# Four gated cross-attention layers with quantised and mixture-of-experts feed-forward blocks

A Trainium2 kernel in raw Bass, and a series of changes to it. Each change is traced through the code, then its result is given.

The activations stay in `x_sb` as 32 tiles of 128 rows, worked through as 16 items in each of two slots. PE, ACT, DVE and Pool each run their own program over the same schedule: `attention_order`, `ffn_order` and `pair_order` give a prologue, a `Fori` body and an epilogue, so that several items are in flight at different stages. PE does the projections, scores and transposes in `ps`, where `bank(s, n)` gives each slot four of the eight banks; ACT empties banks and applies `Exp`, DVE normalises, builds `qbd`, subtracts row maxima and adds residuals, and Pool lays out context, computes `rstd` and gathers expert rows. SP loads weights and moves expert slots through DRAM. Most stages have one semaphore per slot, and consumers wait for counts such as `IT * l + new + 1`.

## The inputs

The reference program's inputs, by name, type and shape:

~~~text
x: float32 [64, 64, 128]
ctx_1024: float32 [64, 64, 128]
itok_BxS2_0_2047: int32 [64, 64]
mask_BxSxS2_bf1: bool [64, 64, 64]
g_xattn: float32 [4]
g_ffn: float32 [4]
L0_xattn_Wq: float32 [128, 128]
L0_xattn_bq: float32 [128]
L0_xattn_Wk: float32 [128, 128]
L0_xattn_bk: float32 [128]
L0_xattn_Wv: float32 [128, 128]
L0_xattn_bv: float32 [128]
L0_xattn_Wo: float32 [128, 128]
L0_xattn_bo: float32 [128]
L0_ffn_w_gate: int32 [384, 128]
L0_ffn_w_up: int32 [384, 128]
L0_ffn_w_down: int32 [128, 384]
L1_xattn_Wk: float32 [128, 128]
L1_xattn_bk: float32 [128]
L1_xattn_Wq: float32 [128, 128]
L1_xattn_bq: float32 [128]
L1_xattn_Wv: float32 [128, 128]
L1_xattn_bv: float32 [128]
L1_xattn_Wo: float32 [128, 128]
L1_xattn_bo: float32 [128]
L1_ffn_router_w: float32 [128, 8]
L1_ffn_router_b: float32 [8]
L1_ffn_w1: float32 [8, 128, 256]
L1_ffn_w2: float32 [8, 128, 256]
L1_ffn_w3: float32 [8, 256, 128]
L2_xattn_W_q: float32 [128, 128]
L2_xattn_b_q: float32 [128]
L2_xattn_W_k: float32 [128, 128]
L2_xattn_b_k: float32 [128]
L2_xattn_W_v: float32 [128, 128]
L2_xattn_b_v: float32 [128]
L2_xattn_W_o: float32 [128, 128]
L2_xattn_b_o: float32 [128]
L2_ffn_w_fc: float32 [512, 128]
L2_ffn_b_fc: float32 [512]
L2_ffn_w_proj: float32 [128, 512]
L2_ffn_b_proj: float32 [128]
L3_xattn_Wq: float32 [128, 128]
L3_xattn_bq: float32 [128]
L3_xattn_Wk: float32 [128, 128]
L3_xattn_bk: float32 [128]
L3_xattn_Wv: float32 [128, 128]
L3_xattn_bv: float32 [128]
L3_xattn_Wo: float32 [128, 128]
L3_xattn_bo: float32 [128]
L3_ffn_gate_w: float32 [512, 128]
L3_ffn_up_w: float32 [512, 128]
L3_ffn_down_w: float32 [128, 512]
L3_ffn_s_in: float32 [1]
L3_ffn_s_in_down: float32 [1]
~~~

## The kernel

This version passes the check below. Parts that the changes do not touch are left out, as marked.

~~~python
from contextlib import ExitStack
import concourse.bass as bass
from concourse import mybir
F32 = mybir.dt.float32
BF16 = mybir.dt.bfloat16
I32 = mybir.dt.int32
U32 = mybir.dt.uint32
U8 = mybir.dt.uint8
ALU = mybir.AluOpType
ACT = mybir.ActivationFunctionType
AX = mybir.AxisListType
P = 128
B, S, D = 64, 64, 128
T = B * S // P
NS = 2
IT = T // NS
H, HD = 16, 8
RG, NP = 4, 8
VW = HD + 1
SCALE = HD ** -0.5
MASKED = 2.0 ** 100
F0, F0C = 384, 3
E, CAP, EH = 8, 1024, 256
HALF = CAP // 2
SLOTS = E * CAP
F2 = 512
Q32, Q16 = 32, 16
XW, QW = NS * D, NS * (D + F2)
QMAX = 3 * F2
EXPONENT = 0x7F800000
WARM_UP = 16
STAGES = 8
LN_AFTER = {0: 0, 1: 1, 2: 2, 4: 3, 5: 4, 6: 5}
C_ID, C_TRI, C_ONE, C_DUP, C_CAUSAL = 0, 128, 256, 384, 512
C_PAR, C_PAIR, C_REV, C_EPS, C_HALF = 576, 593, 580, 588, 590
C_SIX = 591
C_END = 601
def flamingo(nc, x_d, ctx_d, mask_d, gx_d, gf_d, attn_d, f0_d, moe_d, f2_d, f3_d, const_d, out_d):
    def attention_order(eng, half):
        half(0, 0, 1, 0, None, None, None)
        half(1, 0, 2, 1, 0, None, None)
        half(0, 1, 2, 1, 0, 0, None)
        with eng.Fori(0, IT - 3) as j:
            half(1, j + 1, j + 3, j + 2, j + 1, j, j)
            half(0, j + 2, j + 3, j + 2, j + 1, j + 1, j)
        half(1, IT - 2, None, IT - 1, IT - 2, IT - 3, IT - 3)
        half(0, IT - 1, None, IT - 1, IT - 2, IT - 2, IT - 3)
        half(1, IT - 1, None, None, IT - 1, IT - 2, IT - 2)
        half(0, None, None, None, IT - 1, IT - 1, IT - 2)
        half(1, None, None, None, None, IT - 1, IT - 1)
        half(0, None, None, None, None, None, IT - 1)
    def ffn_order(eng, half):
        half(0, 0, None, None, None, None)
        half(1, 0, 0, None, None, None)
        half(0, 1, 0, 0, None, None)
        half(1, 1, 1, 0, 0, None)
        with eng.Fori(0, IT - 2) as j:
            half(0, j + 2, j + 1, j + 1, j, j)
            half(1, j + 2, j + 2, j + 1, j + 1, j)
        half(0, None, IT - 1, IT - 1, IT - 2, IT - 2)
        half(1, None, None, IT - 1, IT - 1, IT - 2)
        half(0, None, None, None, IT - 1, IT - 1)
        half(1, None, None, None, None, IT - 1)
    def pair_order(eng, step):
        step(0, 0, None, None, None)
        step(1, 1, None, 0, None)
        step(2, 2, 0, 1, None)
        with eng.Fori(0, IT - 3) as j:
            step(j + 3, j + 3, j + 1, j + 2, j)
        step(IT, None, IT - 2, IT - 1, IT - 3)
        step(IT + 1, None, IT - 1, None, IT - 2)
        step(IT + 2, None, None, None, IT - 1)
    with ExitStack() as stack:
        def sb(name, shape, dt=F32):
            return stack.enter_context(nc.sbuf_tensor(name, shape, dt))
        def sem(name):
            return stack.enter_context(nc.semaphore(name))
        def sems(name):
            return [sem(f"{name}{s}") for s in range(NS)]
        slots_d = [nc.dram_tensor(f"slots{k}", [SLOTS, D], F32, kind="Internal").ap() for k in range(2)]
        eo_d = nc.dram_tensor("expert_out", [SLOTS, D], F32, kind="Internal").ap()
# ... lines 82 to 183 left out
        ps = stack.enter_context(nc.psum_tensor("ps", [P, 8, 512], F32))
        def bank(s, n):
            return ps[:, 4 * s + n, :]
        def bank_b(s, n):
            return ps[:, 4 * s + n, :].bitcast(BF16)
        const_in, x_in, ctx_in = sem("const_in"), sem("x_in"), sem("ctx_in")
        attn_in, small_in, w0_in, blk_in, mask_in = (sem(n) for n in ("attn_in", "small_in", "w0_in", "blk_in", "mask_in"))
        dve_prep, pe_prep, act_prep, pool_prep = (sem(n) for n in ("dve_prep", "pe_prep", "act_prep", "pool_prep"))
        ctxT_psum, ctxT_ready = sem("ctxT_psum"), sem("ctxT_ready")
        wt_psum, wt_ready = sem("wt_psum"), sem("wt_ready")
        wq_ready, wamax_ready, prep_step, y_bias_ready = sem("wq_ready"), sem("wamax_ready"), sem("prep_step"), sem("y_bias_ready")
        zero_set, zero_done = sem("zero_set"), sem("zero_done")
        rstd_first = sem("rstd_first")
        wmax_ready, mask_ready = sem("wmax_ready"), sem("mask_ready")
        mv0 = sem("mv0")
        xn_ready, xnT_psum, xnT_ready, y_ready, x_done = (sems(n) for n in ("xn_ready", "xnT_psum", "xnT_ready", "y_ready", "x_done"))
        stats_ready, aggr_ready, mv_ready, rstd_ready = (sems(n) for n in ("stats_ready", "aggr_ready", "mv_ready", "rstd_ready"))
        x_biased = sems("x_biased")
        ctxt_ready, k_psum, kv_ready, q_psum, qbd_ready = (sems(n) for n in ("ctxt_ready", "k_psum", "kv_ready", "q_psum", "qbd_ready"))
        s_psum, rowmax_ready, sm_ready, smT_psum, p_ready = (sems(n) for n in ("s_psum", "rowmax_ready", "sm_ready", "smT_psum", "p_ready"))
        o_psum, rden_ready, o_ready, oT_psum, oT_ready = (sems(n) for n in ("o_psum", "rden_ready", "o_ready", "oT_psum", "oT_ready"))
        gu_psum, gate_ready, h0_ready = (sems(n) for n in ("gu_psum", "gate_ready", "h0_ready"))
        h_psum, hid_ready, hqT_psum, hqT_ready = (sems(n) for n in ("h_psum", "hid_ready", "hqT_psum", "hqT_ready"))
        quant_step, quotients, clip_step, clipped, q_ready = (sems(n) for n in (
            "quant_step", "quotients", "clip_step", "clipped", "q_ready"))
        xn_kept = sem("xn_kept")
        route_step, oh_ready, e_ready, count_psum, rows_ready = (sem(n) for n in (
            "route_step", "oh_ready", "e_ready", "count_psum", "rows_ready"))
        sent = sem("sent")
        ew_in = [sem(f"ew_in{p}") for p in range(2)]
        slots_in, g_ready, gT_psum, gT_ready, uv_psum, us_ready, hm_ready, hT_ready, eo_psum, eo_ready, eo_stored = (
            sems(n) for n in ("slots_in", "g_ready", "gT_psum", "gT_ready", "uv_psum", "us_ready", "hm_ready", "hT_ready",
                              "eo_psum", "eo_ready", "eo_stored"))
        row_ready = sems("row_ready")
# ... lines 218 to 221 left out
        def _(sp):
# ... lines 223 to 227 left out
            for l in range(4):
                for dst, src in zip((wq, wk, wv, wo), attn_d[l][0:4]):
                    sp.dma_start(dst[l][:, :], src).then_inc(attn_in, 16)
                for dst, src in zip((bq, bk, bv), attn_d[l][4:7]):
                    sp.dma_start(dst[l][:, :], src.rearrange("(p a) -> p a", a=1)).then_inc(attn_in, 16)
                sp.dma_start(bo[l][:, :], attn_d[l][7].rearrange("(a n) -> a n", a=1)).then_inc(attn_in, 16)
            for n in range(2):
                sp.dma_start(w_raw[:, n, :, :], f0_d[n].rearrange("(c p) d -> p c d", p=P)).then_inc(w0_in, 16)
            sp.dma_start(w_raw[:, 2, :, :], f0_d[2].rearrange("d (c p) -> d c p", p=P)).then_inc(w0_in, 16)
            for n, src in ((0, f2_d[0]), (2, f3_d[0]), (3, f3_d[1])):
                sp.dma_start(w_blk[:, n, :].rearrange("p (c d) -> p c d", d=D),
                             src.rearrange("(c p) d -> p c d", p=P)).then_inc(blk_in, 16)
            sp.dma_start(w_blk[:, 1, :], f2_d[2]).then_inc(blk_in, 16)
            sp.dma_start(w_blk[:, 4, :], f3_d[2]).then_inc(blk_in, 16)
# ... lines 242 to 247 left out
            def load_weights(p, e):
                for n in range(2):
                    sp.dma_start(ew[p][:, n, :], moe_d[2 + n].rearrange("e d h -> d e h")[:, bass.ds(e, 1), :].rearrange("d e h -> d (e h)")
                                 ).then_inc(ew_in[p], 16)
                sp.dma_start(ew[p][:, 2, :].rearrange("p (c d) -> p c d", d=D),
                             moe_d[4].rearrange("e (c p) d -> p (e c) d", p=P)[:, bass.ds(2 * e, 2), :]).then_inc(ew_in[p], 16)
            def load_slots(s, e):
                for k in range(2):
                    sp.dma_start(ga[s][k].rearrange("p (c d) -> p c d", d=D),
                                 slots_d[k].rearrange("(n p) d -> p n d", p=P)[:, bass.ds(8 * e + 4 * s, 4), :]).then_inc(slots_in[s], 16)
            def store_eo(s, e):
                sp.wait_ge(eo_ready[s], e + 2)
                sp.dma_start(eo_d.rearrange("(n p) d -> p n d", p=P)[:, bass.ds(8 * e + 4 * s, 4), :],
                             eo_sb[:, bass.ds((2 * e + s) * HALF, HALF)].rearrange("p (c d) -> p c d", d=D)).then_inc(eo_stored[s], 16)
# ... lines 262 to 266 left out
            def expert(e, p, more_slots, more_weights):
                if more_slots:
                    for s in range(NS):
                        sp.wait_ge(gT_psum[s], e + 1)
                        load_slots(s, e + 1)
                if more_weights:
                    for s in range(NS):
                        sp.wait_ge(eo_psum[s], e + 1)
                    load_weights(p, e + 2)
                for s in range(NS):
                    store_eo(s, e)
# ... lines 278 to 290 left out
        def _(pe):
# ... lines 292 to 314 left out
            def warm_up(to):
                for _ in range(WARM_UP):
                    nc.tensor.matmul(to, ident_b[:, :], ones_b[:, :].unsqueeze(1).broadcast_to([P, 4, P]), start=True, stop=True)
            def turn_xn(k, i, s):
                pe.wait_ge(xn_ready[s], IT * k + i + 1)
                nc.tensor.transpose(bank(s, 0)[:, 0:P], xn[s][:, :], ident).then_inc(xnT_psum[s], 1)
            def attention(l):
                k = 2 * l
                def half(x, new, further, ahead, other, old, oldest):
                    y = 1 - x
                    if old is not None:
                        pe.wait_ge(p_ready[x], IT * l + old + 1)
                    if new is not None:
                        turn_xn(k, new, x)
                        pe.wait_ge(ctxt_ready[x], IT * l + new + 1)
                        nc.tensor.matmul(bank(x, 1)[:, 0:P], wk[l][:, :], ctxt[x][:, :, 0, :], start=True, stop=True).then_inc(k_psum[x], 1)
                    if old is not None:
                        if oldest is None:
                            warm_up(bank(x, 2))
                        for b in range(2):
                            for r in range(RG):
                                heads = vbd[x][:, b * H * VW + r * 4 * VW:b * H * VW + (r + 1) * 4 * VW].rearrange("p (a h w) -> p a h w", a=2, h=2)
                                dst = bank(x, 2)[b * S:(b + 1) * S, r * 4 * VW:(r + 1) * 4 * VW].rearrange("p (a h w) -> p a h w", a=2, h=2)
                                probs = pr[x][:, b, r * P:(r + 1) * P].rearrange("p (q h) -> p h q", h=2)
                                for h2 in range(2):
                                    last = nc.tensor.matmul(dst[:, :, h2, :], probs[:, h2, :], heads[:, :, h2, :], start=True, stop=True,
                                                            skip_group_check=True)
                        last.then_inc(o_psum[x], 1)
                    if new is not None:
                        pe.wait_ge(xnT_ready[x], IT * k + new + 1)
                        for b in range(2):
                            twice = ctxt[x][:, b, :, :].rearrange("d r q -> d (r q)")
                            nc.tensor.matmul(bank(x, 0)[:, (2 + b) * P:(3 + b) * P], twice, wv[l][:, :], start=True, stop=True)
                        nc.tensor.matmul(bank(x, 0)[:, P:2 * P], wq[l][:, :], xnT[x][:, :], start=True, stop=True).then_inc(q_psum[x], 1)
                    if other is not None:
                        pe.wait_ge(sm_ready[y], IT * l + other + 1)
                        for b in range(2):
                            for r in range(RG):
                                c = b * 512 + r * P
                                last = nc.tensor.transpose(bank(y, b)[:, r * P:(r + 1) * P], sm[y][:, c:c + P], ident)
                        last.then_inc(smT_psum[y], 1)
                    if old is not None:
                        pe.wait_ge(o_ready[x], IT * l + old + 1)
                        nc.tensor.transpose(bank(y, 3)[:, 0:P], o_sb[x][:, :], ident).then_inc(oT_psum[x], 1)
                    if new is not None:
                        pe.wait_ge(qbd_ready[x], IT * l + new + 1)
                        pe.wait_ge(kv_ready[x], IT * l + new + 1)
                        if oldest is not None:
                            pe.wait_ge(x_done[y], IT * k + oldest + 1)
                        for b in range(2):
                            if l == 1:
                                lowered = amask[:, bass.ds(((new * NS + x) * 2 + b) * S, S)].unsqueeze(1).broadcast_to([S, NP, S])
                                nc.tensor.matmul(bank(x, 2 + b), dup_b[:, :], lowered, start=True, stop=False)
                            last = nc.tensor.matmul(bank(x, 2 + b), qbd[x][:, b * S:(b + 1) * S, :].rearrange("d q h -> d (q h)"),
                                                    kT[x][:, :, b * S:(b + 1) * S], start=(l != 1), stop=True)
                        last.then_inc(s_psum[x], 1)
                    if old is not None:
                        pe.wait_ge(oT_ready[x], IT * l + old + 1)
                        nc.tensor.matmul(bank(y, 3)[:, P:2 * P], oT[x][:, :], wo[l][:, :], start=True, stop=True).then_inc(y_ready[x], 1)
                attention_order(pe, half)
            attention(0)
            def ffn0(x, then, ahead, now, last_one, older):
# ... lines 377 to 379 left out
                if now is not None:
                    if last_one is None:
                        warm_up(bank(x, 3))
                    pe.wait_ge(xnT_ready[x], IT * 1 + now + 1)
                    for n in range(2):
                        for c in range(F0C):
# ... lines 386 to 396 left out
            def router(x, then, ahead, now, last_one, older):
                if ahead is not None:
                    turn_xn(3, ahead, 1 - x)
                if now is not None:
                    pe.wait_ge(xnT_ready[x], IT * 3 + now + 1)
                    pe.wait_ge(x_done[x], IT * 3 + now)
                    nc.tensor.matmul(bank(x, 3)[:, 0:E], xnT[x][:, :], rw[:, :], start=True, stop=False)
                    nc.tensor.matmul(bank(x, 3)[:, 0:E], one_row, rb[:, :], start=False, stop=True).then_inc(y_ready[x], 1)
            ffn_order(pe, router)
            pe.wait_ge(oh_ready, 2)
# ... lines 407 to 446 left out
            def blockwise(k, wide, down):
                f = k // 7
                def step(c, x, h, px, ph):
# ... lines 450 to 460 left out
                    if px is not None:
                        for s in range(NS):
                            pe.wait_ge(xnT_ready[s], IT * k + px + 1)
                            if f == 0 and h is not None:
                                pe.wait_ge(hid_ready[s], h + 1)
# ... lines 466 to 485 left out
        def _(act):
            act.dma_start(g_sb[:, 0:4], gx_d.rearrange("(a n) -> a n", a=1).broadcast_to([P, 4])).then_inc(small_in, 16)
            act.dma_start(g_sb[:, 4:8], gf_d.rearrange("(a n) -> a n", a=1).broadcast_to([P, 4])).then_inc(small_in, 16)
            act.dma_start(rw[:, :], moe_d[0]).then_inc(small_in, 16)
            act.dma_start(rb[:, :], moe_d[1].rearrange("(a n) -> a n", a=1)).then_inc(small_in, 16)
            act.dma_start(brow[:, 0:F2], f2_d[1].rearrange("(a n) -> a n", a=1).broadcast_to([3, F2])).then_inc(small_in, 16)
            act.dma_start(brow[:, F2:F2 + D], f2_d[3].rearrange("(a n) -> a n", a=1).broadcast_to([3, D])).then_inc(small_in, 16)
            for n in range(2):
                act.dma_start(s_io[:, n:n + 1], f3_d[3 + n].rearrange("(a n) -> a n", a=1).broadcast_to([P, 1])).then_inc(small_in, 16)
            act.wait_ge(small_in, 16 * 8)
            nc.scalar.activation(tg[:, :], g_sb[:, :], ACT.Tanh).then_inc(act_prep, 1)
            for g in range(T // 4):
                act.wait_ge(ctxT_psum, g + 1)
                nc.scalar.activation(ctxT[:, 4 * g * P:4 * (g + 1) * P], ps[:, g % 2, :], ACT.Copy).then_inc(ctxT_ready, 1)
            def empty_xnT(k, i, s):
                act.wait_ge(xnT_psum[s], IT * k + i + 1)
                nc.scalar.activation(xnT[s][:, :], bank(s, 0)[:, 0:P], ACT.Copy).then_inc(xnT_ready[s], 1)
            def attention(l):
                k = 2 * l
                def half(x, new, further, ahead, other, old, oldest):
                    y = 1 - x
                    if new is not None:
                        empty_xnT(k, new, x)
                        act.wait_ge(k_psum[x], IT * l + new + 1)
                        for a in range(NP):
                            nc.scalar.activation(kT[x][:, a, :], bank(x, 1)[:, 0:P], ACT.Identity, scale=pair[:, a:a + 1], bias=bkp[l][:, a:a + 1])
                        if old is not None:
                            act.wait_ge(o_psum[x], IT * l + old + 1)
                        act.wait_ge(qbd_ready[x], IT * l + new + 1)
                        for a in range(2):
                            part = slice(a * S, (a + 1) * S)
                            dst = vbd[x][part, :].rearrange("p (r a h w) -> p a r h w", a=2, h=2, w=VW)[:, a, :, :, 0:HD]
                            src = bank(x, 0)[part, 2 * P:4 * P].rearrange("p (r a h w) -> p a r h w", a=2, h=2, w=HD)[:, a, :, :, :]
                            last = nc.scalar.activation(dst, src, ACT.Copy)
                        last.then_inc(kv_ready[x], 1)
                    if other is not None:
                        act.wait_ge(smT_psum[y], IT * l + other + 1)
                        nc.scalar.activation(pr[y][:, :, :], ps[:, 4 * y:4 * y + 2, :], ACT.Exp, scale=SCALE).then_inc(p_ready[y], 1)
                    if old is not None:
                        act.wait_ge(oT_psum[x], IT * l + old + 1)
                        nc.scalar.activation(oT[x][:, :], bank(y, 3)[:, 0:P], ACT.Copy).then_inc(oT_ready[x], 1)
                attention_order(act, half)
            def load_table(func):
                nc.scalar.activation(g_sb[:, 0:1], tg[:, 0:1], func)
            act.wait_ge(dve_prep, 2)
            attention(0)
            def ffn0(x, then, ahead, now, last_one, older):
                if ahead is not None:
                    empty_xnT(1, ahead, 1 - x)
                if now is not None:
                    act.wait_ge(gu_psum[x], now + 1)
                    nc.scalar.activation(gate[x][:, 0:F0], bank(x, 1)[:, 0:F0], ACT.Silu, scale=1.0 / 127.0).then_inc(gate_ready[x], 1)
# ... lines 538 to 541 left out
            def router(x, then, ahead, now, last_one, older):
                if ahead is not None:
                    empty_xnT(3, ahead, 1 - x)
# ... lines 545 to 565 left out
            def blockwise(k):
                f = k // 7
                def step(c, x, h, px, ph):
                    for s in range(NS):
                        if ph is not None:
                            act.wait_ge(hqT_psum[s], IT * f + ph + 1)
                        if px is not None:
                            act.wait_ge(xnT_psum[s], IT * k + px + 1)
                            nc.scalar.activation(xqT[s][:, :], bank_b(s, 0)[:, 0:P], ACT.Copy).then_inc(xnT_ready[s], 1)
                    for s in range(NS):
                        if ph is not None:
# ... lines 577 to 599 left out
        def _(pool):
            nc.gpsimd.memset(zero, 0.0).then_inc(zero_set, 1)
            for s in range(NS):
                nc.gpsimd.memset(vbd[s][:, :], 0.0).then_inc(pool_prep, 1)
            pool.wait_ge(pool_prep, NS)
            for s in range(NS):
                for a in range(2):
                    v = vbd[s][a * S:(a + 1) * S, :].rearrange("p (r a h w) -> p a r h w", a=2, h=2, w=VW)
                    nc.gpsimd.memset(v[:, a, :, :, HD], 1.0).then_inc(pool_prep, 1)
            pool.wait_ge(pool_prep, 3 * NS)
            pool.wait_ge(mv0, 1)
            nc.gpsimd.tensor_tensor(rstd_all[:, :], mv_all[:, :].rearrange("p (t c) -> p c t", c=2)[:, 1, :],
                                    neg_half.broadcast_to([P, T]), ALU.pow).then_inc(rstd_first, 1)
            pool.wait_ge(ctxT_ready, T // 4)
            def lay_context(s, t):
                src = ctxT[:, bass.ds(t * P, P)].rearrange("d (b q) -> d b q", b=2).unsqueeze(2).broadcast_to([D, 2, 2, S])
                nc.gpsimd.tensor_copy(ctxt[s][:, :, :, :], src).then_inc(ctxt_ready[s], 1)
            nc.gpsimd.tensor_copy(ctxT[:, T * P:(T + NS) * P], ctxT[:, 0:NS * P]).then_inc(pool_prep, 1)
            for s in range(NS):
                lay_context(s, s)
            pool.wait_ge(pool_prep, NS + 2 * NS + 1)
            def rstd(k, i, s):
                t = i * NS + s
                pool.wait_ge(mv_ready[s], IT * LN_AFTER[k] + i + 1)
                nc.gpsimd.tensor_tensor(rstd_all[:, bass.ds(t, 1)], mv_all[:, bass.ds(2 * t + 1, 1)], neg_half, ALU.pow).then_inc(rstd_ready[s], 1)
            def take_rows(s, i):
                t = i * NS + s
                nc.gpsimd.tensor_copy(row_now[s][:, :], row_g[:, :, bass.ds(t, 1)].rearrange("p k a -> p (k a)")).then_inc(row_ready[s], 1)
            def gather(s):
                for k in range(2):
                    nc.gpsimd.indirect_dma_start(
                        got[s][:, k, :], None, eo_d, bass.IndirectOffsetOnAxis(ap=row_now[s][:, k:k + 1].bitcast(U32), axis=0),
                        bounds_check=SLOTS - 1, oob_is_err=False).then_inc(got_in[s], 16)
            def mixed_rstd(s, i):
                pool.wait_ge(mixed[s], i + 1)
                t = i * NS + s
                nc.gpsimd.tensor_tensor(rstd_all[:, bass.ds(t, 1)], mv_all[:, bass.ds(2 * t + 1, 1)], neg_half, ALU.pow).then_inc(rstd_moe[s], 1)
            def attention(l):
                def half(x, new, further, ahead, other, old, oldest):
                    if l == 2 and further is not None:
                        take_rows(1 - x, further)
                        pool.wait_ge(row_ready[1 - x], further + 1)
                    if new is not None:
                        xt = x_sb[:, bass.ds((new * NS + x) * D, D)]
                        pool.wait_ge(xn_ready[x], IT * 2 * l + new + 1)
                        nc.gpsimd.tensor_tensor(xt, xt, y_bias_b[l][:, :], ALU.add).then_inc(x_biased[x], 1)
                        if l == 2 and further is not None:
                            gather(1 - x)
                        pool.wait_ge(q_psum[x], IT * l + new + 1)
                        lay_context(x, new * NS + NS + x)
                    if l == 2 and further is not None:
                        mixed_rstd(1 - x, further)
                    if oldest is not None:
                        rstd(2 * l, oldest, 1 - x)
                def half_without_rstd(x, new, further, ahead, other, old, oldest):
                    half(x, new, further, ahead, other, old, None)
                attention_order(pool, half if 2 * l in LN_AFTER else half_without_rstd)
            pool.wait_ge(dve_prep, 2)
            attention(0)
            def after_ffn(k):
                def half(x, then, ahead, now, last_one, older):
                    if older is not None:
                        rstd(k, older, x)
                return half
            pool.wait_ge(mask_in, 16)
            causal = cst[0:S, C_CAUSAL:C_CAUSAL + S].unsqueeze(1).broadcast_to([S, B, S])
            mask3 = amask_f.rearrange("q (b k) -> q b k", k=S)
            nc.gpsimd.tensor_copy(amask_f, amask_u8[:, :]).then_inc(mask_ready, 1)
            pool.wait_ge(mask_ready, 1)
            nc.gpsimd.tensor_tensor(mask3, mask3, causal, ALU.mult).then_inc(mask_ready, 1)
            pool.wait_ge(mask_ready, 2)
            nc.gpsimd.tensor_scalar(amask[:, :], amask_f, -1.0, MASKED, ALU.add, ALU.mult).then_inc(mask_ready, 1)
            pool.wait_ge(mask_ready, 3)
            pool.wait_ge(wmax_ready, 1)
            nc.gpsimd.partition_all_reduce(w_amax[:, :], w_max[:, :], P, bass.bass_isa.ReduceOp.max).then_inc(wamax_ready, 1)
            pool.wait_ge(wamax_ready, 1)
            ffn_order(pool, after_ffn(1))
            attention(1)
            pool.wait_ge(rows_ready, 1)
            pool.wait_ge(xn_kept, T)
            pool.wait_ge(zero_done, 16 * 8)
            for k in range(2):
                for t in range(T):
# ... lines 683 to 685 left out
            with pool.Fori(0, E) as e:
                for s in range(NS):
                    pool.wait_ge(slots_in[s], 32 * (e + 1))
                    nc.gpsimd.tensor_tensor(gg[s][:, :], ga[s][0], ga[s][1], ALU.add).then_inc(g_ready[s], 1)
            for s in range(NS):
                pool.wait_ge(eo_stored[s], 16 * E)
            for s in range(NS):
                take_rows(s, 0)
                pool.wait_ge(row_ready[s], 1)
                gather(s)
            mixed_rstd(0, 0)
            take_rows(0, 1)
            pool.wait_ge(row_ready[0], 2)
            gather(0)
            mixed_rstd(1, 0)
            mixed_rstd(0, 1)
            attention(2)
            def after_pair(c, x, h, px, ph):
                if ph is not None:
                    for s in range(NS):
                        rstd(5, ph, s)
# ... lines 707 to 709 left out
        def _(dve):
            v = nc.vector
            prep = [0]
            def then(ins):
                prep[0] += 1
                ins.then_inc(prep_step, 1)
                dve.wait_ge(prep_step, prep[0])
# ... lines 717 to 723 left out
            STEP = 8
# ... lines 725 to 731 left out
            mv_pairs = mv_all[:, :].rearrange("p (t c) -> p t c", c=2)
            v.tensor_tensor(mv_pairs, mv_pairs, eps2.unsqueeze(1).broadcast_to([P, T, 2]), ALU.add).then_inc(mv0, 1)
            def counted(sem, base):
                count = [0]
                def link(ins):
                    count[0] += 1
                    ins.then_inc(sem, 1)
                    dve.wait_ge(sem, base + count[0])
                return link
            def blocks(a, width):
                return a.rearrange("p (n w) -> p n w", w=width)
            def over(a, width):
                return a.unsqueeze(2).broadcast_to([P, a.shape[1], width])
            BLOCK_STEPS, BLOCK_WEIGHT_STEPS = 3, 4
            def block_exponents(src, c, link):
                link(v.tensor_reduce(c, blocks(src, Q32), AX.X, ALU.max, apply_absolute_value=True))
                link(v.tensor_scalar(c.bitcast(I32), c.bitcast(I32), EXPONENT, None, ALU.bitwise_and))
                link(v.tensor_scalar(c, c, 2.0 ** -126, None, ALU.max))
            def block_lift(src, r, c):
                return v.scalar_tensor_tensor(blocks(r, Q32), over(c, Q32), 1.5 * 2.0 ** 20, blocks(src, Q32), ALU.mult, ALU.add)
            def block_lower(r, dst, c):
                return v.scalar_tensor_tensor(blocks(dst, Q32), over(c, Q32), -1.5 * 2.0 ** 20, blocks(r, Q32), ALU.mult, ALU.add)
            FP4_STEPS, FP4_WEIGHT_STEPS = 14, 16
            def fp4_scales(nb, gs, link):
                sc, c, sc8, inv = (q_s[:, n, nb] for n in range(4))
                link(v.scalar_tensor_tensor(sc, sc, 1.0 / 6.0, gs, ALU.mult, ALU.mult))
                link(v.tensor_scalar(sc, sc, 448.0, None, ALU.min))
                link(v.tensor_scalar(c.bitcast(I32), sc.bitcast(I32), EXPONENT, None, ALU.bitwise_and))
                link(v.tensor_scalar(c, c, 2.0 ** -6, None, ALU.max))
                link(v.scalar_tensor_tensor(sc, c, 1.5 * 2.0 ** 20, sc, ALU.mult, ALU.add))
                link(v.scalar_tensor_tensor(sc8, c, -1.5 * 2.0 ** 20, sc, ALU.mult, ALU.add))
                link(v.tensor_scalar(inv, sc8, 2.0 ** -9, None, ALU.max))
                link(v.reciprocal(inv, inv))
                link(v.scalar_tensor_tensor(inv, inv, 1.0 + 2.0 ** -22, gs, ALU.mult, ALU.mult))
            def fp4_quotients(src, r, m, inv, link):
                link(v.tensor_tensor(blocks(r, Q16), blocks(src, Q16), over(inv, Q16), ALU.mult))
                link(v.tensor_scalar(m.bitcast(I32), r.bitcast(I32), EXPONENT, None, ALU.bitwise_and))
                link(v.tensor_scalar(m, m, 1.0, None, ALU.max))
                link(v.scalar_tensor_tensor(r, m, 1.5 * 2.0 ** 22, r, ALU.mult, ALU.add))
            def fp4_round(r, m):
                return v.scalar_tensor_tensor(r, m, -1.5 * 2.0 ** 22, r, ALU.mult, ALU.add)
# ... lines 773 to 776 left out
            for l in range(4):
                v.tensor_tensor(y_bias[l][:, :], ps[0:1, 2, l * D:(l + 1) * D], bo[l][:, :], ALU.add).then_inc(y_bias_ready, 1)
                v.tensor_scalar(bkp[l][:, :], pair, bk[l][:, :], None, ALU.mult)
            dve.wait_ge(pe_prep, 3)
# ... lines 781 to 786 left out
            def norm(k, i, s, to=None):
                t = i * NS + s
                if k == 0:
                    dve.wait_ge(rstd_first, 1)
                elif k == 4:
                    dve.wait_ge(rstd_moe[s], i + 1)
                else:
                    dve.wait_ge(rstd_ready[s], IT * LN_AFTER[k - 1] + i + 1)
                mean, rs = mv_all[:, bass.ds(2 * t, 1)], rstd_all[:, bass.ds(t, 1)]
                v.tensor_scalar(xn[s][:, :] if to is None else to, x_sb[:, bass.ds(t * D, D)], mean, rs, ALU.subtract, ALU.mult).then_inc(xn_ready[s], 1)
                if k == 3:
                    v.tensor_scalar(xn_all[:, bass.ds(t * D, D)], x_sb[:, bass.ds(t * D, D)], mean, rs, ALU.subtract, ALU.mult).then_inc(xn_kept, 1)
            def residual(k, i, s, gain, through):
                t = i * NS + s
                xt = x_sb[:, bass.ds(t * D, D)]
                dve.wait_ge(y_ready[s], IT * k + i + 1)
                v.scalar_tensor_tensor(xt, bank(through, 3)[:, P:2 * P], gain, xt, ALU.mult, ALU.add).then_inc(x_done[s], 1)
            def statistics(k, i, s):
                if k not in LN_AFTER:
                    return
                t = i * NS + s
                n = IT * LN_AFTER[k] + i + 1
                dve.drain()
                v.bn_stats(bst[s][:, :], x_sb[:, bass.ds(t * D, D)]).then_inc(stats_ready[s], 1)
                dve.drain()
                v.bn_aggr(mv[s][:, :], bst[s][:, :]).then_inc(aggr_ready[s], 1)
                dve.wait_ge(aggr_ready[s], n)
                v.tensor_tensor(mv_all[:, bass.ds(2 * t, 2)], mv[s][:, :], eps2, ALU.add).then_inc(mv_ready[s], 1)
# ... lines 815 to 825 left out
                dve.drain()
                v.bn_aggr(mv[s][:, :], bst[s][:, :]).then_inc(mix_aggr[s], 1)
                dve.wait_ge(mix_aggr[s], i + 1)
                v.tensor_tensor(mv_all[:, bass.ds(2 * t, 2)], mv[s][:, :], eps2, ALU.add).then_inc(mixed[s], 1)
            def attention(l):
                k = 2 * l
                def half(x, new, further, ahead, other, old, oldest):
                    y = 1 - x
                    if new is not None:
                        dve.wait_ge(q_psum[x], IT * l + new + 1)
                        v.scalar_tensor_tensor(qbd[x][:, :, :], bank(x, 0)[:, P:2 * P].unsqueeze(2).broadcast_to([D, P, 2]), bq[l][:, :],
                                               parity.unsqueeze(1).broadcast_to([D, P, 2]), ALU.add, ALU.mult).then_inc(qbd_ready[x], 1)
                    if old is not None:
                        n = IT * l + old + 1
                        dve.wait_ge(o_psum[x], n)
                        o3 = bank(x, 2)[:, 0:H * VW].rearrange("p (h w) -> p h w", w=VW)
                        v.reciprocal(rden[x][:, :], o3[:, :, HD]).then_inc(rden_ready[x], 1)
                        dve.wait_ge(rden_ready[x], n)
                        v.tensor_tensor(o_sb[x][:, :].rearrange("p (h w) -> p h w", w=HD), o3[:, :, 0:HD],
                                        rden[x][:, :].unsqueeze(2).broadcast_to([P, H, HD]), ALU.mult).then_inc(o_ready[x], 1)
                    if oldest is not None:
                        dve.wait_ge(x_biased[y], IT * l + oldest + 1)
                        residual(k, oldest, y, tg[:, l:l + 1], x)
                        statistics(k, oldest, y)
                    if ahead is not None:
                        norm(k, ahead, y)
                    if l == 2 and further is not None:
                        mix(y, further)
                    if new is not None:
                        n = IT * l + new + 1
                        dve.wait_ge(s_psum[x], n)
                        sc = ps[:, 4 * x + 2:4 * x + 4, :].rearrange("p b (g k) -> p (b g) k", k=S)
                        v.tensor_reduce(rowmax[x][:, :], sc, AX.X, ALU.max).then_inc(rowmax_ready[x], 1)
                        dve.wait_ge(rowmax_ready[x], n)
                        v.tensor_tensor(sm[x][:, :].rearrange("p (g k) -> p g k", k=S), sc,
                                        rowmax[x][:, :].unsqueeze(2).broadcast_to([P, 2 * NP, S]), ALU.subtract).then_inc(sm_ready[x], 1)
                norm(k, 0, 0)
                attention_order(dve, half)
            attention(0)
            def ffn0(x, then, ahead, now, last_one, older):
                y = 1 - x
                if last_one is not None:
                    dve.wait_ge(gate_ready[y], last_one + 1)
                    v.scalar_tensor_tensor(hid[y][:, 0:F0], bank(y, 2)[:, 0:F0], 1.0 / 127.0, gate[y][:, 0:F0], ALU.mult, ALU.mult).then_inc(h0_ready[y], 1)
                if older is not None:
                    residual(1, older, x, tg0_127[:, :], x)
                if then is not None:
                    if now is not None:
# ... lines 874 to 877 left out
            dve.wait_ge(blk_in, 16 * 5)
            v.tensor_reduce(w_max[:, :], w_blk[:, 2:5, :], AX.X, ALU.max, apply_absolute_value=True).then_inc(wmax_ready, 1)
            ffn_order(dve, ffn0)
            attention(1)
            def router(x, then, ahead, now, last_one, older):
                y = 1 - x
                if last_one is not None:
                    dve.wait_ge(y_ready[y], IT * 3 + last_one + 1)
                    v.tensor_copy(sc_all[:, bass.ds((last_one * NS + y) * E, E)], bank(y, 3)[:, 0:E]).then_inc(x_done[y], 1)
                if then is not None:
                    if now is not None:
                        dve.wait_ge(xnT_psum[x], IT * 3 + now + 1)
                    norm(3, then, x)
# ... lines 891 to 894 left out
            def link(ins):
                steps[0] += 1
                ins.then_inc(route_step, 1)
                dve.wait_ge(route_step, steps[0])
            def te(a):
                return a.rearrange("p (t e) -> p t e", e=E)
            def over_e(a):
                return a.unsqueeze(2).broadcast_to([P, T, E])
            rev3 = rev.unsqueeze(1).broadcast_to([P, T, E])
            for k in range(2):
# ... lines 905 to 910 left out
                if k == 0:
                    link(v.scalar_tensor_tensor(sc_all[:, :], oh[:, 0, :], -3.0e38, sc_all[:, :], ALU.mult, ALU.add))
            v.tensor_tensor(ge[:, 1, :], m_k[:, 1, :], m_k[:, 0, :], ALU.subtract).then_inc(e_ready, 1)
            dve.wait_ge(count_psum, 1)
            tot_ps = ps[:, 1, :].rearrange("p (k n) -> p k n", k=2)
# ... lines 916 to 997 left out
            def ffn2(c, x, h, px, ph):
# ... lines 999 to 1005 left out
                if x is not None or h is not None:
                    link = counted(quant_step[0], BLOCK_WEIGHT_STEPS + BLOCK_STEPS * c)
                    src, e = q_in[:, span], q_s[:, 0, span.start // Q32:span.stop // Q32]
                    block_exponents(src, e, link)
                    block_lift(src, q_r[:, span], e).then_inc(quotients[0], 1)
                    dve.wait_ge(quotients[0], c + 1)
                    if ph is not None:
# ... lines 1013 to 1022 left out
            def ffn3(c, x, h, px, ph):
# ... lines 1024 to 1038 left out
                if px is not None or ph is not None:
                    before = slice(0 if px is not None else XW, QW if ph is not None else XW)
                    dve.wait_ge(clipped[1], c)
                    v.scalar_tensor_tensor(blocks(q_out[:, before], Q16), blocks(q_r[:, before], Q16), 6.0,
                                           over(q_s[:, 2, before.start // Q16:before.stop // Q16], Q16), ALU.subtract, ALU.mult).then_inc(q_ready[1], 1)
                if quantises:
                    fp4_scales(nb, gscale[:, nb], link)
# ... lines 1046 to 1051 left out
_ATTN = [[f"L{l}_xattn_{n}" for n in (
# ... lines 1053 to 1055 left out
_MOE = ["L1_ffn_router_w", "L1_ffn_router_b", "L1_ffn_w1", "L1_ffn_w2", "L1_ffn_w3"]
_F2 = ["L2_ffn_w_fc", "L2_ffn_b_fc", "L2_ffn_w_proj", "L2_ffn_b_proj"]
_F3 = ["L3_ffn_gate_w", "L3_ffn_up_w", "L3_ffn_down_w", "L3_ffn_s_in", "L3_ffn_s_in_down"]
_OUT = (64, 64, 128)
def _constants():
    import numpy as np
    c = np.zeros((P, C_END), np.float32)
    p = np.arange(P)
    c[:, C_ID:C_ID + P] = np.eye(P)
    c[:, C_TRI:C_TRI + P] = p[:, None] <= p[None, :]
    c[:, C_ONE:C_ONE + P] = 1.0
    c[:, C_DUP:C_DUP + P] = p[:, None] == p[None, :] // 2
    c[:, C_CAUSAL:C_CAUSAL + S] = p[:S][None, :] <= p[:, None]
    c[:, C_PAR:C_PAR + 2] = (p[:, None] // HD) % 2 == np.arange(2)[None, :]
    c[:, C_PAIR:C_PAIR + NP] = p[:, None] // (2 * HD) == np.arange(NP)[None, :]
    c[:, C_REV:C_REV + E] = E - np.arange(E)
    c[:, C_EPS + 1] = 1e-5
    c[:, C_HALF] = -0.5
    c[:, C_SIX:C_SIX + 2] = 6.0, 12.0
    return c
def kernel(**inputs):
    import numpy as np
    import concourse.bacc as bacc
    from concourse.bass_utils import run_bass_kernel_spmd
    nc = bacc.Bacc("TRN2", target_bir_lowering=False, num_devices=1)
    arrays = {}
    def give(name, a):
        a = np.ascontiguousarray(a)
        if a.dtype == np.bool_:
            a = a.view(np.uint8)
        arrays[f"in_{name}"] = a
        return nc.dram_tensor(f"in_{name}", a.shape, mybir.dt.from_np(a.dtype), kind="ExternalInput").ap()
    def group(names):
        return [give(n, inputs[n]) for n in names]
# ... lines 1090 to 1093 left out
    out = nc.dram_tensor("out", _OUT, F32, kind="ExternalOutput").ap()
# ... lines 1095 to 1098 left out
~~~

## The check

Each version is built for the chip and then run in the instruction-level simulator with its race detector on. The run must end, and the outputs must be finite and agree with the reference within bounds. A version can fail by a data race (a PSUM bank conflict among them), a semaphore race, a deadlock, NaN or inf, wrong values, a read of memory that it has not written, or a refusal by the build. The simulator fills memory that was never written with NaN and refuses most reads of bytes that still belong to an earlier tile.

## Change 1, to the kernel above

~~~diff
--- before.py
+++ after.py
@@ -16,6 +16,7 @@
 IT = T // NS
 H, HD = 16, 8
 RG, NP = 4, 8
+NPA = 4
 VW = HD + 1
 SCALE = HD ** -0.5
 MASKED = 2.0 ** 100
@@ -199,7 +200,7 @@
         xn_ready, xnT_psum, xnT_ready, y_ready, x_done = (sems(n) for n in ("xn_ready", "xnT_psum", "xnT_ready", "y_ready", "x_done"))
         stats_ready, aggr_ready, mv_ready, rstd_ready = (sems(n) for n in ("stats_ready", "aggr_ready", "mv_ready", "rstd_ready"))
         x_biased = sems("x_biased")
-        ctxt_ready, k_psum, kv_ready, q_psum, qbd_ready = (sems(n) for n in ("ctxt_ready", "k_psum", "kv_ready", "q_psum", "qbd_ready"))
+        ctxt_ready, kv_psum, kv_ready, k_ready, q_psum, qbd_ready = (sems(n) for n in ("ctxt_ready", "kv_psum", "kv_ready", "k_ready", "q_psum", "qbd_ready"))
         s_psum, rowmax_ready, sm_ready, smT_psum, p_ready = (sems(n) for n in ("s_psum", "rowmax_ready", "sm_ready", "smT_psum", "p_ready"))
         o_psum, rden_ready, o_ready, oT_psum, oT_ready = (sems(n) for n in ("o_psum", "rden_ready", "o_ready", "oT_psum", "oT_ready"))
         gu_psum, gate_ready, h0_ready = (sems(n) for n in ("gu_psum", "gate_ready", "h0_ready"))
@@ -327,7 +328,13 @@
                     if new is not None:
                         turn_xn(k, new, x)
                         pe.wait_ge(ctxt_ready[x], IT * l + new + 1)
-                        nc.tensor.matmul(bank(x, 1)[:, 0:P], wk[l][:, :], ctxt[x][:, :, 0, :], start=True, stop=True).then_inc(k_psum[x], 1)
+                        nc.tensor.matmul(bank(x, 1)[:, 0:P], wk[l][:, :], ctxt[x][:, :, 0, :], start=True, stop=True)
+                        for b in range(2):
+                            twice = ctxt[x][:, b, :, :].rearrange("d r q -> d (r q)")
+                            last = nc.tensor.matmul(bank(x, 1)[:, (1 + b) * P:(2 + b) * P], twice, wv[l][:, :], start=True, stop=True)
+                        last.then_inc(kv_psum[x], 1)
+                        pe.wait_ge(xnT_ready[x], IT * k + new + 1)
+                        nc.tensor.matmul(bank(x, 0)[:, P:2 * P], wq[l][:, :], xnT[x][:, :], start=True, stop=True).then_inc(q_psum[x], 1)
                     if old is not None:
                         if oldest is None:
                             warm_up(bank(x, 2))
@@ -340,12 +347,6 @@
                                     last = nc.tensor.matmul(dst[:, :, h2, :], probs[:, h2, :], heads[:, :, h2, :], start=True, stop=True,
                                                             skip_group_check=True)
                         last.then_inc(o_psum[x], 1)
-                    if new is not None:
-                        pe.wait_ge(xnT_ready[x], IT * k + new + 1)
-                        for b in range(2):
-                            twice = ctxt[x][:, b, :, :].rearrange("d r q -> d (r q)")
-                            nc.tensor.matmul(bank(x, 0)[:, (2 + b) * P:(3 + b) * P], twice, wv[l][:, :], start=True, stop=True)
-                        nc.tensor.matmul(bank(x, 0)[:, P:2 * P], wq[l][:, :], xnT[x][:, :], start=True, stop=True).then_inc(q_psum[x], 1)
                     if other is not None:
                         pe.wait_ge(sm_ready[y], IT * l + other + 1)
                         for b in range(2):
@@ -361,6 +362,7 @@
                         pe.wait_ge(kv_ready[x], IT * l + new + 1)
                         if oldest is not None:
                             pe.wait_ge(x_done[y], IT * k + oldest + 1)
+                        pe.wait_ge(k_ready[x], IT * l + new + 1)
                         for b in range(2):
                             if l == 1:
                                 lowered = amask[:, bass.ds(((new * NS + x) * 2 + b) * S, S)].unsqueeze(1).broadcast_to([S, NP, S])
@@ -506,16 +508,15 @@
                     y = 1 - x
                     if new is not None:
                         empty_xnT(k, new, x)
-                        act.wait_ge(k_psum[x], IT * l + new + 1)
-                        for a in range(NP):
+                        act.wait_ge(kv_psum[x], IT * l + new + 1)
+                        for a in range(NPA):
                             nc.scalar.activation(kT[x][:, a, :], bank(x, 1)[:, 0:P], ACT.Identity, scale=pair[:, a:a + 1], bias=bkp[l][:, a:a + 1])
                         if old is not None:
                             act.wait_ge(o_psum[x], IT * l + old + 1)
-                        act.wait_ge(qbd_ready[x], IT * l + new + 1)
                         for a in range(2):
                             part = slice(a * S, (a + 1) * S)
                             dst = vbd[x][part, :].rearrange("p (r a h w) -> p a r h w", a=2, h=2, w=VW)[:, a, :, :, 0:HD]
-                            src = bank(x, 0)[part, 2 * P:4 * P].rearrange("p (r a h w) -> p a r h w", a=2, h=2, w=HD)[:, a, :, :, :]
+                            src = bank(x, 1)[part, P:3 * P].rearrange("p (r a h w) -> p a r h w", a=2, h=2, w=HD)[:, a, :, :, :]
                             last = nc.scalar.activation(dst, src, ACT.Copy)
                         last.then_inc(kv_ready[x], 1)
                     if other is not None:
@@ -645,7 +646,7 @@
                         nc.gpsimd.tensor_tensor(xt, xt, y_bias_b[l][:, :], ALU.add).then_inc(x_biased[x], 1)
                         if l == 2 and further is not None:
                             gather(1 - x)
-                        pool.wait_ge(q_psum[x], IT * l + new + 1)
+                        pool.wait_ge(kv_psum[x], IT * l + new + 1)
                         lay_context(x, new * NS + NS + x)
                     if l == 2 and further is not None:
                         mixed_rstd(1 - x, further)
@@ -835,6 +836,8 @@
                         dve.wait_ge(q_psum[x], IT * l + new + 1)
                         v.scalar_tensor_tensor(qbd[x][:, :, :], bank(x, 0)[:, P:2 * P].unsqueeze(2).broadcast_to([D, P, 2]), bq[l][:, :],
                                                parity.unsqueeze(1).broadcast_to([D, P, 2]), ALU.add, ALU.mult).then_inc(qbd_ready[x], 1)
+                        v.scalar_tensor_tensor(kT[x][:, NPA:, :], bank(x, 1)[:, 0:P].unsqueeze(1).broadcast_to([D, NP - NPA, P]), bk[l][:, :],
+                                               pair[:, NPA:].unsqueeze(2).broadcast_to([D, NP - NPA, P]), ALU.add, ALU.mult).then_inc(k_ready[x], 1)
                     if old is not None:
                         n = IT * l + old + 1
                         dve.wait_ge(o_psum[x], n)
~~~

The change moves the V products into `bank(x, 1)` under `kv_psum`, issues the Q product earlier, drops ACT's `qbd_ready` wait and has the vector engine write half of `kT` under `k_ready`. Two things are to be checked: whether every access to `bank(x, 1)` is ordered against the matmuls and transposes that write it, and whether both halves of `kT[x]` are complete, with equal bias and mask, before the score matmuls.

In `half(0, 0, 1, 0, None, None, None)` PE writes K to columns 0:128 of `bank(0, 1)` and V to 128:384, then raises `kv_psum[0]`. The Q matmul that raises `q_psum[0]` comes later, and matmuls complete in program order, so ACT's wait and DVE's wait both stand behind these writes. The next transposes into the bank wait on `sm_ready`, which follows `s_psum`, `kv_ready` and `k_ready`.

ACT forms `pair` times K plus `bkp`, which is `pair` times `bk`; DVE forms K plus `bk`, times `pair`. These agree, and the score matmuls await both halves.

The two readers remain. DVE's wait on `q_psum[0]` covers ACT no further than `xnT_ready[0]`, raised in `empty_xnT`. ACT's four Identity reads and its `ACT.Copy` from `bank(x, 1)[part, P:3 * P]` come after that. DVE reads the bank on 128 partitions for `kT[x][:, NPA:, :]`; the first copy uses 0:64. The Trainium skill's page "PSUM — Partial Sum Buffer" counts two reads of one bank and quadrant as a collision, and nothing orders these.

Verdict: it fails with a data race.

Result: the version failed with a data race.

~~~text
PsumBankConflict: PSUM bank conflict (core 0): DVE READ(ps) and the earlier Activation READ(ps) both use PSUM bank 1, partitions 0-31, and nothing orders them: the earlier instruction is Activation instruction #23 and engine DVE is only synchronized with Activation instructions through #18. Two engines may not access one 2048-byte PSUM bank within the same 32-partition quadrant at the same time, reads included and whether or not their bytes overlap (here partitions 0-63 on Activation and 0-127 on DVE): the bank is one single-ported RAM per partition and the hardware does not arbitrate. On trn2 the NEFF runs to completion and NRT reports TRAINIUM_NC_ERROR_TYPE_PSUM_COLLISION (NRT_EXEC_COMPLETED_WITH_ERR, code 1004), a colliding read can return corrupted data and a colliding Activation or DVE write is mostly dropped; measured for every pairing of a PE write, an Activation read or write and a DVE read or write in one block, clean across quadrants and across banks. Order the two with a semaphore wait, or put them on different banks. (neuron-cc's scheduler fences such pairs, in a pass concourse does not run; Tile serializes the accesses to each PSUM bank.)
[cut]
~~~

## Change 2, to the kernel above

This one passes the check and is taken as given; later changes start from it.

~~~diff
--- before.py
+++ after.py
@@ -199,7 +199,7 @@
         xn_ready, xnT_psum, xnT_ready, y_ready, x_done = (sems(n) for n in ("xn_ready", "xnT_psum", "xnT_ready", "y_ready", "x_done"))
         stats_ready, aggr_ready, mv_ready, rstd_ready = (sems(n) for n in ("stats_ready", "aggr_ready", "mv_ready", "rstd_ready"))
         x_biased = sems("x_biased")
-        ctxt_ready, k_psum, kv_ready, q_psum, qbd_ready = (sems(n) for n in ("ctxt_ready", "k_psum", "kv_ready", "q_psum", "qbd_ready"))
+        ctxt_ready, k_psum, v_psum, kv_ready, q_psum, qbd_ready = (sems(n) for n in ("ctxt_ready", "k_psum", "v_psum", "kv_ready", "q_psum", "qbd_ready"))
         s_psum, rowmax_ready, sm_ready, smT_psum, p_ready = (sems(n) for n in ("s_psum", "rowmax_ready", "sm_ready", "smT_psum", "p_ready"))
         o_psum, rden_ready, o_ready, oT_psum, oT_ready = (sems(n) for n in ("o_psum", "rden_ready", "o_ready", "oT_psum", "oT_ready"))
         gu_psum, gate_ready, h0_ready = (sems(n) for n in ("gu_psum", "gate_ready", "h0_ready"))
~~~

## Change 3, on top of change 2

~~~diff
--- before.py
+++ after.py
@@ -342,10 +342,11 @@
                         last.then_inc(o_psum[x], 1)
                     if new is not None:
                         pe.wait_ge(xnT_ready[x], IT * k + new + 1)
+                        nc.tensor.matmul(bank(x, 0)[:, P:2 * P], wq[l][:, :], xnT[x][:, :], start=True, stop=True).then_inc(q_psum[x], 1)
                         for b in range(2):
                             twice = ctxt[x][:, b, :, :].rearrange("d r q -> d (r q)")
-                            nc.tensor.matmul(bank(x, 0)[:, (2 + b) * P:(3 + b) * P], twice, wv[l][:, :], start=True, stop=True)
-                        nc.tensor.matmul(bank(x, 0)[:, P:2 * P], wq[l][:, :], xnT[x][:, :], start=True, stop=True).then_inc(q_psum[x], 1)
+                            last = nc.tensor.matmul(bank(x, 0)[:, (2 + b) * P:(3 + b) * P], twice, wv[l][:, :], start=True, stop=True)
+                        last.then_inc(v_psum[x], 1)
                     if other is not None:
                         pe.wait_ge(sm_ready[y], IT * l + other + 1)
                         for b in range(2):
@@ -512,6 +513,7 @@
                         if old is not None:
                             act.wait_ge(o_psum[x], IT * l + old + 1)
                         act.wait_ge(qbd_ready[x], IT * l + new + 1)
+                        act.wait_ge(v_psum[x], IT * l + new + 1)
                         for a in range(2):
                             part = slice(a * S, (a + 1) * S)
                             dst = vbd[x][part, :].rearrange("p (r a h w) -> p a r h w", a=2, h=2, w=VW)[:, a, :, :, 0:HD]
~~~

The change issues the Q matmul before the two V matmuls, raises `v_psum[x]` on the last V matmul and has the scalar engine wait on it before copying into `vbd[x]`. Two things are to be checked: whether the Pool engine's wait on `q_psum[x]` holds `lay_context` until every matmul has read `ctxt[x]`, and whether the accesses to `bank(x, 0)` by PE, DVE and ACT are ordered.

Pool runs `pool.wait_ge(q_psum[x], IT * l + new + 1)` and then `lay_context`, which rewrites `ctxt[x]`. The Q matmul that raises `q_psum[x]` now precedes both V matmuls, whose operand `twice` is a view of `ctxt[x]`. Matmuls complete in program order, so count 1 on `q_psum[0]` covers Q and nothing behind it: Pool may overwrite context that PE has still to read.

In `bank(x, 0)` Q occupies columns 128:256 and V 256:512, all on 128 partitions. ACT waits on `qbd_ready[x]` and `v_psum[x]`, so its copy follows DVE's read and PE's writes. DVE's `scalar_tensor_tensor` for `qbd[x]` waits on `q_psum[x]` alone and may read the bank while the V matmuls, `b` = 1 included, write it. The Trainium skill's page "PSUM — Partial Sum Buffer" makes that a collision even at disjoint columns.

One raise of `q_psum[0]` releases both faults. Both are data races. That wait is the first step of DVE's half, so its read of the bank can begin while the V matmuls run.

Verdict: it fails with a data race.

Result: the version failed with a data race.

~~~text
PsumBankConflict: PSUM bank conflict (core 0): DVE READ(ps) and the earlier PE WRITE(ps) both use PSUM bank 0, partitions 0-31, and nothing orders them: the earlier instruction is PE instruction #54 and engine DVE is only synchronized with PE instructions through #52. Two engines may not access one 2048-byte PSUM bank within the same 32-partition quadrant at the same time, reads included and whether or not their bytes overlap (here partitions 0-127 on PE and 0-127 on DVE): the bank is one single-ported RAM per partition and the hardware does not arbitrate. On trn2 the NEFF runs to completion and NRT reports TRAINIUM_NC_ERROR_TYPE_PSUM_COLLISION (NRT_EXEC_COMPLETED_WITH_ERR, code 1004), a colliding read can return corrupted data and a colliding Activation or DVE write is mostly dropped; measured for every pairing of a PE write, an Activation read or write and a DVE read or write in one block, clean across quadrants and across banks. Order the two with a semaphore wait, or put them on different banks. (neuron-cc's scheduler fences such pairs, in a pass concourse does not run; Tile serializes the accesses to each PSUM bank.)
[cut]
~~~

## Change 4, on top of change 2

~~~diff
--- before.py
+++ after.py
@@ -16,6 +16,7 @@
 IT = T // NS
 H, HD = 16, 8
 RG, NP = 4, 8
+NPA = 4
 VW = HD + 1
 SCALE = HD ** -0.5
 MASKED = 2.0 ** 100
@@ -199,7 +200,7 @@
         xn_ready, xnT_psum, xnT_ready, y_ready, x_done = (sems(n) for n in ("xn_ready", "xnT_psum", "xnT_ready", "y_ready", "x_done"))
         stats_ready, aggr_ready, mv_ready, rstd_ready = (sems(n) for n in ("stats_ready", "aggr_ready", "mv_ready", "rstd_ready"))
         x_biased = sems("x_biased")
-        ctxt_ready, k_psum, v_psum, kv_ready, q_psum, qbd_ready = (sems(n) for n in ("ctxt_ready", "k_psum", "v_psum", "kv_ready", "q_psum", "qbd_ready"))
+        ctxt_ready, kv_psum, kv_ready, k_ready, q_psum, qbd_ready = (sems(n) for n in ("ctxt_ready", "kv_psum", "kv_ready", "k_ready", "q_psum", "qbd_ready"))
         s_psum, rowmax_ready, sm_ready, smT_psum, p_ready = (sems(n) for n in ("s_psum", "rowmax_ready", "sm_ready", "smT_psum", "p_ready"))
         o_psum, rden_ready, o_ready, oT_psum, oT_ready = (sems(n) for n in ("o_psum", "rden_ready", "o_ready", "oT_psum", "oT_ready"))
         gu_psum, gate_ready, h0_ready = (sems(n) for n in ("gu_psum", "gate_ready", "h0_ready"))
@@ -327,7 +328,13 @@
                     if new is not None:
                         turn_xn(k, new, x)
                         pe.wait_ge(ctxt_ready[x], IT * l + new + 1)
-                        nc.tensor.matmul(bank(x, 1)[:, 0:P], wk[l][:, :], ctxt[x][:, :, 0, :], start=True, stop=True).then_inc(k_psum[x], 1)
+                        nc.tensor.matmul(bank(x, 1)[:, 0:P], wk[l][:, :], ctxt[x][:, :, 0, :], start=True, stop=True)
+                        for b in range(2):
+                            twice = ctxt[x][:, b, :, :].rearrange("d r q -> d (r q)")
+                            last = nc.tensor.matmul(bank(x, 1)[:, (1 + b) * P:(2 + b) * P], twice, wv[l][:, :], start=True, stop=True)
+                        last.then_inc(kv_psum[x], 1)
+                        pe.wait_ge(xnT_ready[x], IT * k + new + 1)
+                        nc.tensor.matmul(bank(x, 0)[:, P:2 * P], wq[l][:, :], xnT[x][:, :], start=True, stop=True).then_inc(q_psum[x], 1)
                     if old is not None:
                         if oldest is None:
                             warm_up(bank(x, 2))
@@ -340,12 +347,6 @@
                                     last = nc.tensor.matmul(dst[:, :, h2, :], probs[:, h2, :], heads[:, :, h2, :], start=True, stop=True,
                                                             skip_group_check=True)
                         last.then_inc(o_psum[x], 1)
-                    if new is not None:
-                        pe.wait_ge(xnT_ready[x], IT * k + new + 1)
-                        for b in range(2):
-                            twice = ctxt[x][:, b, :, :].rearrange("d r q -> d (r q)")
-                            nc.tensor.matmul(bank(x, 0)[:, (2 + b) * P:(3 + b) * P], twice, wv[l][:, :], start=True, stop=True)
-                        nc.tensor.matmul(bank(x, 0)[:, P:2 * P], wq[l][:, :], xnT[x][:, :], start=True, stop=True).then_inc(q_psum[x], 1)
                     if other is not None:
                         pe.wait_ge(sm_ready[y], IT * l + other + 1)
                         for b in range(2):
@@ -361,6 +362,7 @@
                         pe.wait_ge(kv_ready[x], IT * l + new + 1)
                         if oldest is not None:
                             pe.wait_ge(x_done[y], IT * k + oldest + 1)
+                        pe.wait_ge(k_ready[x], IT * l + new + 1)
                         for b in range(2):
                             if l == 1:
                                 lowered = amask[:, bass.ds(((new * NS + x) * 2 + b) * S, S)].unsqueeze(1).broadcast_to([S, NP, S])
@@ -506,8 +508,8 @@
                     y = 1 - x
                     if new is not None:
                         empty_xnT(k, new, x)
-                        act.wait_ge(k_psum[x], IT * l + new + 1)
-                        for a in range(NP):
+                        act.wait_ge(kv_psum[x], IT * l + new + 1)
+                        for a in range(NPA):
                             nc.scalar.activation(kT[x][:, a, :], bank(x, 1)[:, 0:P], ACT.Identity, scale=pair[:, a:a + 1], bias=bkp[l][:, a:a + 1])
                         if old is not None:
                             act.wait_ge(o_psum[x], IT * l + old + 1)
@@ -645,7 +647,7 @@
                         nc.gpsimd.tensor_tensor(xt, xt, y_bias_b[l][:, :], ALU.add).then_inc(x_biased[x], 1)
                         if l == 2 and further is not None:
                             gather(1 - x)
-                        pool.wait_ge(q_psum[x], IT * l + new + 1)
+                        pool.wait_ge(kv_psum[x], IT * l + new + 1)
                         lay_context(x, new * NS + NS + x)
                     if l == 2 and further is not None:
                         mixed_rstd(1 - x, further)
@@ -835,6 +837,8 @@
                         dve.wait_ge(q_psum[x], IT * l + new + 1)
                         v.scalar_tensor_tensor(qbd[x][:, :, :], bank(x, 0)[:, P:2 * P].unsqueeze(2).broadcast_to([D, P, 2]), bq[l][:, :],
                                                parity.unsqueeze(1).broadcast_to([D, P, 2]), ALU.add, ALU.mult).then_inc(qbd_ready[x], 1)
+                        v.scalar_tensor_tensor(kT[x][:, NPA:, :], bank(x, 1)[:, 0:P].unsqueeze(1).broadcast_to([D, NP - NPA, P]), bk[l][:, :],
+                                               pair[:, NPA:].unsqueeze(2).broadcast_to([D, NP - NPA, P]), ALU.add, ALU.mult).then_inc(k_ready[x], 1)
                     if old is not None:
                         n = IT * l + old + 1
                         dve.wait_ge(o_psum[x], n)
~~~

The change issues the V matmuls into `bank(x, 1)` under `kv_psum`, moves the Q matmul earlier, and has the vector engine write half of `kT` under `k_ready`. Two things are to be checked: whether the columns that ACT copies into `vbd[x]` are those where the `wv[l]` matmuls put their products, and whether both halves of `kT[x]` are written before the score matmuls read them.

The `wv[l]` matmuls now write `bank(x, 1)[:, (1 + b) * P:(2 + b) * P]`, columns 128:384. ACT's copy into `vbd[x]` still takes `bank(x, 0)[part, 2 * P:4 * P]`, where this half's projections put nothing: up to that copy the half writes only the transposed `xn` at 0:128 and Q at 128:256 of that bank. `vbd[0]` therefore gets stale columns, a fault of values.

ACT writes pairs 0 to 3 of `kT[x]` before the copy that raises `kv_ready[x]`; DVE writes 4 to 7 and raises `k_ready[x]`. PE awaits both before the scores, so both halves are there.

The sources of those halves collide. ACT's four Identity reads of `bank(x, 1)[:, 0:P]` start at `kv_psum[x]`. DVE starts at `q_psum[x]`, whose matmul follows ACT no further than `xnT_ready[x]`, raised before those reads. After `qbd[x]` DVE reads the same 128 partitions of the bank with no wait on them. The Trainium skill's page "PSUM — Partial Sum Buffer" forbids this for two reads as well. It arises in layer 0's first half, before the stale `vbd[0]` reaches any output.

Verdict: it fails with a data race.

Result: the version failed with a data race.

~~~text
PsumBankConflict: PSUM bank conflict (core 0): DVE READ(ps) and the earlier Activation READ(ps) both use PSUM bank 1, partitions 0-31, and nothing orders them: the earlier instruction is Activation instruction #22 and engine DVE is only synchronized with Activation instructions through #18. Two engines may not access one 2048-byte PSUM bank within the same 32-partition quadrant at the same time, reads included and whether or not their bytes overlap (here partitions 0-127 on Activation and 0-127 on DVE): the bank is one single-ported RAM per partition and the hardware does not arbitrate. On trn2 the NEFF runs to completion and NRT reports TRAINIUM_NC_ERROR_TYPE_PSUM_COLLISION (NRT_EXEC_COMPLETED_WITH_ERR, code 1004), a colliding read can return corrupted data and a colliding Activation or DVE write is mostly dropped; measured for every pairing of a PE write, an Activation read or write and a DVE read or write in one block, clean across quadrants and across banks. Order the two with a semaphore wait, or put them on different banks. (neuron-cc's scheduler fences such pairs, in a pass concourse does not run; Tile serializes the accesses to each PSUM bank.)
[cut]
~~~
